# A change to a kernel

A Trainium2 kernel in raw Bass. Each change is traced through the code before it is run; then its result is given, and at the end why.

## The inputs

From the reference program:

~~~python
kernel_name = 'mk_vit_tower_d1_tok_img1024_r4_778d4a'
~~~

The reference program's inputs, by name, type and shape:

~~~text
x: float32 [128, 3, 96, 96]
L0_tok_pixel_masks: float32 [4, 1, 168, 168]
L0_tok_conv_w: float32 [256, 3, 14, 14]
L0_tok_class_emb: float32 [256]
L0_tok_la_ln_q_g: float32 [256]
L0_tok_la_ln_q_b: float32 [256]
L0_tok_la_wq: float32 [256, 256]
L0_tok_la_ln_kv_g: float32 [256]
L0_tok_la_ln_kv_b: float32 [256]
L0_tok_la_wkv: float32 [256, 512]
L0_tok_la_proj_w: float32 [256, 256]
L0_tok_la_proj_b: float32 [256]
L0_tok_ga_ln_q_g: float32 [256]
L0_tok_ga_ln_q_b: float32 [256]
L0_tok_ga_wq: float32 [256, 256]
L0_tok_ga_ln_kv_g: float32 [256]
L0_tok_ga_ln_kv_b: float32 [256]
L0_tok_ga_wkv: float32 [256, 512]
L0_tok_ga_proj_w: float32 [256, 256]
L0_tok_ga_proj_b: float32 [256]
L0_tok_mod_w: float32 [256, 256]
L0_tok_mod_b: float32 [256]
L0_attn_ln_g: float32 [256]
L0_attn_ln_b: float32 [256]
L0_attn_f_in_w: float32 [1024, 256]
L0_attn_f_conv_w: float32 [512, 4]
L0_attn_f_conv_b: float32 [512]
L0_attn_f_xproj_w: float32 [48, 512]
L0_attn_f_dt_w: float32 [512, 16]
L0_attn_f_dt_b: float32 [512]
L0_attn_f_A_log: float32 [512, 16]
L0_attn_f_D_skip: float32 [512]
L0_attn_f_out_w: float32 [256, 512]
L0_attn_b_in_w: float32 [1024, 256]
L0_attn_b_conv_w: float32 [512, 4]
L0_attn_b_conv_b: float32 [512]
L0_attn_b_xproj_w: float32 [48, 512]
L0_attn_b_dt_w: float32 [512, 16]
L0_attn_b_dt_b: float32 [512]
L0_attn_b_A_log: float32 [512, 16]
L0_attn_b_D_skip: float32 [512]
L0_attn_b_out_w: float32 [256, 512]
L0_ffn_gate_w: float32 [8, 256]
L0_ffn_expert_w: float32 [8, 256, 256]
~~~

## The kernel

This version passes the check below. Parts that the changes do not touch are left out, as marked.

~~~python
from contextlib import ExitStack
import concourse.bass as bass
from concourse import mybir
ALU = mybir.AluOpType
ACT = mybir.ActivationFunctionType
AX = mybir.AxisListType
F32 = mybir.dt.float32
BF16 = mybir.dt.bfloat16
B, C, H, DH = 128, 256, 8, 32
P = 128
CH = C // P
W4, K9 = 4, 9
# ... lines 13 to 18 left out
L, DI, NS, R = 5, 512, 16, 16
ST = L - 1
DC = DI // P
NX = R + 2 * NS
GB = P // NS
NG = B // GB
E8 = 8
EPS = 1e-5
# ... lines 27 to 39 left out
class Chain:
    def __init__(self, eng, sem, base=0):
        self.eng, self.sem, self.base, self.n = eng, sem, base, 0
    def link(self, ins):
        ins.then_inc(self.sem, 1)
        self.n += 1
        self.eng.wait_ge(self.sem, self.base + self.n)
    def mark(self, ins):
        ins.then_inc(self.sem, 1)
        self.n += 1
        return self.n
    def upto(self, n):
        self.eng.wait_ge(self.sem, self.base + n)
def tower(nc, a, out):
    top = ExitStack()
    with top:
        def sb(name, shape, dt=F32, ctx=top):
            return ctx.enter_context(nc.sbuf_tensor(name, shape, dt))
        def sem(name):
            return top.enter_context(nc.semaphore(name))
        ps = top.enter_context(nc.psum_tensor("ps", [P, 8 * 512], F32))
        def bank(n, lo=0, hi=512, p=P):
            return ps[0:p, n * 512 + lo:n * 512 + hi]
        ident = sb("ident", [P, P])
        mhalf = sb("mhalf", [P, 16])
# ... lines 65 to 70 left out
        gatew = sb("gatew", [P, CH, E8])
        hbuf = sb("hbuf", [P, L, C])
# ... lines 73 to 150 left out
        PREP = [("q", 6, 2), ("kv", 7, 3), ("gkv", 7, 7), ("gq", 7, 7)]
# ... lines 152 to 161 left out
        with nc.Block() as block:
            @block.sync
            def _(sp):
                def load_x(w, c):
                    src = a["xT"][:, w * WT + c * EN:w * WT + (c + 1) * EN]
                    sp.dma_start(xbuf[:, w % 2, 0:KC - 1, c * EN:(c + 1) * EN],
                                 src[0:(KC - 1) * P].rearrange("(k p) n -> p k n", p=P)).then_inc(x_landed[w % 2][c], 16)
                    sp.dma_start(xbuf[0:KL, w % 2, KC - 1, c * EN:(c + 1) * EN],
                                 src[(KC - 1) * P:KP]).then_inc(x_landed[w % 2][c], 16)
                for k in range(KC):
                    if k % 2 == 0:
                        load_x_tile(sp, k)
                    else:
                        load_conv_tile(sp, k)
                load_x(0, 1)
                load_x(0, 2)
                sp.dma_start(cols[:, :], a["vec_cols"]).then_inc(s_vec, 16)
                sp.dma_start(sel[:, :, :], a["sel"].rearrange("k (d m) -> k d m", d=2)).then_inc(s_vec, 16)
                sp.dma_start(wall[:, :, :], a["wall"].rearrange("(h p) n -> p h n", p=P)).then_inc(s_wall, 16)
                for c in range(EC):
                    load_x(1, c)
                sp.dma_start(rows[:, :], a["vec_rows"].to_broadcast([P, NVR])).then_inc(s_proj, 16)
                for n, name in enumerate(["la_proj_w", "ga_proj_w", "mod_w"]):
                    sp.dma_start(projw[:, n], a[name].rearrange("(h p) n -> p h n", p=P)).then_inc(s_proj, 16)
                for w in (2, 3):
                    sp.wait_ge(emb_ready, 6 * (w - 1))
                    for c in range(EC):
                        load_x(w, c)
                for d in range(2):
                    sp.dma_start(inw[:, d], a["in_wT"][d].rearrange("(h p) n -> p h n", p=P)).then_inc(s_late, 16)
                    sp.dma_start(xpw[:, d], a["xproj_wT"][d].rearrange("(c p) n -> p c n", p=P)).then_inc(s_late, 16)
                    for g in range(GB):
                        sp.dma_start(expA[g * NS:(g + 1) * NS, d], a["A_logT"][d]).then_inc(s_late, 16)
                sp.dma_start(gatew[:, :, :], a["gate_wT"].rearrange("(h p) n -> p h n", p=P)).then_inc(s_late, 16)
                sp.wait_ge(s_dtz, 1)
                for d in range(2):
                    sp.dma_start(dtw[0:R, d], a["dt_wT"][d]).then_inc(s_late, 16)
                    sp.dma_start(dtw[32:33, d], a["dt_b"][d]).then_inc(s_late, 16)
                sp.wait_ge(s_late, 16 * (2 * (2 + GB) + 1 + 4))
            @block.gpsimd
            def _(pool):
                pool.memset(ident[:, :], 0.0).then_inc(s_const, 1)
                pool.memset(maskb[:, :, :], 0.0).then_inc(s_const, 1)
                pool.memset(mhalf[:, :], -0.5).then_inc(s_const, 1)
                pool.wait_ge(s_const, 3)
                pool.affine_select(out=ident[:, :], in_=ident[:, :], compare_op=ALU.not_equal, fill=1.0, base=0,
                                   pattern=[[-1, P]], channel_multiplier=1).then_inc(s_const, 1)
                pool.memset(dtw[:, :, :], 0.0).then_inc(s_dtz, 1)
                pool.wait_ge(s_const, 4)
                for j in range(NG):
                    pool.tensor_tensor(maskb[:, :, :], maskb[:, :, :],
                                       ident[:, j * GB:(j + 1) * GB].unsqueeze(2).to_broadcast([P, GB, NS]),
                                       ALU.add).then_inc(s_const, 1)
                    pool.wait_ge(s_const, 5 + j)
                pool.wait_ge(s_vec, 32)
                pool.tensor_copy(selb[:, :, :], sel[:, :, :]).then_inc(s_const, 1)
                for w in range(W4):
                    pool.wait_ge(veps_ready, 2 * w + 1)
                    pool.tensor_tensor(rstd[:, K9:K9 + 1], veps[:, K9:K9 + 1], mhalf[:, 0:1], ALU.pow).then_inc(rstd_ready, 1)
                    pool.wait_ge(veps_ready, 2 * w + 2)
                    pool.tensor_tensor(rstd[:, 0:K9], veps[:, 0:K9], mhalf[:, 0:K9], ALU.pow).then_inc(rstd_ready, 1)
                pool.wait_ge(gve_ready, 1)
                pool.tensor_tensor(grs[:, 1:W4 + 1], gve[:, 1:W4 + 1], mhalf[:, 0:W4], ALU.pow).then_inc(grs_ready, 1)
                pool.wait_ge(gve_ready, 2)
                pool.tensor_tensor(grs[:, 0:1], gve[:, 0:1], mhalf[:, 0:1], ALU.pow).then_inc(grs_ready, 1)
                pool.wait_ge(xv_ready, 1)
                pool.tensor_tensor(xr[:, 0:W4 - 1], xv[:, 0:W4 - 1], mhalf[:, 0:W4 - 1], ALU.pow).then_inc(xr_ready, 1)
                for n in range(2):
                    t = W4 - 1 + n
                    pool.wait_ge(xv_ready, 2 + n)
                    pool.tensor_tensor(xr[:, t:t + 1], xv[:, t:t + 1], mhalf[:, 0:1], ALU.pow).then_inc(xr_ready, 1)
            @block.tensor
            def _(pe):
# ... lines 235 to 252 left out
                def offset(i):
                    s, b_, _ = PREP[i]
# ... lines 255 to 265 left out
                def mean(i):
                    s, _, b_ = PREP[i]
# ... lines 268 to 323 left out
                def keep_clock(n, b_):
                    for _ in range(n):
                        pe.matmul(bank(b_), ident[:, :], wall[:, 0, 0:512], start=True, stop=True)
# ... lines 327 to 419 left out
            def _(act):
# ... lines 421 to 428 left out
                def copy_offset(i):
                    s, b_, _ = PREP[i]
# ... lines 431 to 492 left out
            def _(dve):
# ... lines 494 to 505 left out
                def centre(i):
                    s, _, b_ = PREP[i]
# ... lines 508 to 610 left out
                def local(w):
# ... lines 612 to 617 left out
                    dve.tensor_tensor(lo[:, w % 2, :], bank(LB[w][1], 0, C), row("proj_b", C), ALU.add).then_inc(lo_ready, 1)
# ... lines 619 to 621 left out
                def token_out(w):
                    dve.wait_ge(mod_ready, w + 1)
                    dve.tensor_tensor(hbuf[:, w, :], bank(LB[w][4], 0, C), row("mod_b", C), ALU.add).then_inc(mod_copied, 1)
                def token_stats(lo_, hi_):
# ... lines 626 to 630 left out
                    dve.tensor_scalar(xv[:, lo_:hi_], xmv[:, lo_:hi_, 1], 1.0 + EPS, EPS * EPS, ALU.mult,
                                      ALU.add).then_inc(xv_ready, 1)
                def token_normed(lo_, hi_, k):
                    dve.wait_ge(xr_ready, k)
                    for t in range(lo_, hi_):
                        dve.tensor_scalar(xn[:, t, :], hbuf[:, t, :], xmv[:, t, 0:1], xr[:, t:t + 1], ALU.subtract,
                                          ALU.mult).then_inc(xn_ready, 1)
# ... lines 638 to 661 left out
                dve.tensor_scalar(gve[:, 1:W4 + 1], gmv[:, 1:W4 + 1, 1], EPS, None, ALU.add).then_inc(gve_ready, 1)
# ... lines 663 to 678 left out
                dve.tensor_scalar(gve[:, 0:1], gmv[:, 0:1, 1], EPS, None, ALU.add).then_inc(gve_ready, 1)
# ... lines 680 to 688 left out
                def by_rstd(dst, src):
                    for w in range(W4):
                        ins = dve.tensor_scalar(dst[:, w, :], src[:, w, :], grs[:, W4 - 1 - w:W4 - w], None, ALU.mult)
# ... lines 692 to 695 left out
                dve.tensor_tensor(gsc[:, :, :], gsc[:, :, :], gmx[:, :].unsqueeze(1).to_broadcast([P, W4, H]),
                                  ALU.subtract).then_inc(gsc_ready, 1)
# ... lines 698 to 704 left out
                for lo_, hi_ in ((0, 2), (2, W4)):
                    dve.tensor_tensor(prod[:, lo_:hi_, :].rearrange("p k (h d) -> p (k h) d", h=H),
                                      gkvs[:, lo_:hi_, C:2 * C].rearrange("p k (h d) -> p k h d", h=H),
                                      gex[:, lo_:hi_, :].unsqueeze(3).to_broadcast([P, hi_ - lo_, H, DH]),
                                      ALU.mult).then_inc(gag_ready, 1)
# ... lines 710 to 715 left out
                ch.link(dve.tensor_tensor(hbuf[:, W4, :], bank(7, 0, C), qn[:, :], ALU.add))
# ... lines 717 to 719 left out
        siluz = sb("siluz", [P, 2, L, DI])
        skip = sb("skip", [P, 2, L, DI])
# ... lines 722 to 728 left out
        diagD = sb("diagD", [P, 2, DC, P], ctx=pre)
# ... lines 730 to 737 left out
        xcT = sb("xcT", [P, 2, DC, L * B], ctx=pre)
# ... lines 739 to 746 left out
        outw = sb("outw", [P, 2, DC, C])
        expw = sb("expw", [P, CH, E8 * C])
        ytok = sb("ytok", [P, 2, L, DI])
# ... lines 750 to 791 left out
        def prepare_tensor(pe):
            def xi(n):
                d, c = divmod(n, DC)
# ... lines 795 to 805 left out
            def xp(d):
                for lo_, hi_ in ((0, 512), (512, L * B)):
                    for c in range(DC):
                        mm = pe.matmul(wide(XP_SLOT[d], lo_, hi_, NX), xpw[:, d, c, :], xcT[:, d, c, lo_:hi_],
                                       start=(c == 0), stop=(c == DC - 1))
                mm.then_inc(dbl_ready, 1)
            def bc(d):
                pe.wait_ge(dbl_copied, 2 * d + 2)
                for t in range(L):
                    mm = pe.transpose(wide(BC_SLOT[d], t * NX, (t + 1) * NX), dbl[:, d, t * B:(t + 1) * B],
                                      ident[0:NX, 0:NX])
                mm.then_inc(bc_ready, 1)
            def spread_c(d):
                pe.wait_ge(cd_ready, d + 1)
                for t in range(L):
                    mm = pe.transpose(wide(CD_SLOT[d], t * P, (t + 1) * P), cd[:, t, :, :].rearrange("p g n -> p (g n)"),
                                      ident[:, :])
                mm.then_inc(cdT_ready, 1)
            def xt(n):
# ... lines 825 to 827 left out
                for c in range(DC):
                    pe.transpose(wide(n % 2, c * P, (c + 1) * P), xcT[:, d, c, t * B:(t + 1) * B], ident[:, :])
                for c in range(DC):
# ... lines 831 to 844 left out
            pe.wait_ge(xc_ready, DC)
# ... lines 846 to 858 left out
            pe.wait_ge(xc_ready, 2 * DC)
# ... lines 860 to 910 left out
        def prepare_scalar(act):
# ... lines 912 to 914 left out
            def conv_begin(n):
                d, c = divmod(n, DC)
# ... lines 917 to 921 left out
            def conv_end(n):
                d, c = divmod(n, DC)
                act.wait_ge(acc_ready, n + 1)
                act.activation(xcT[:, d, c, :], acc[:, n % 2, :], ACT.Silu).then_inc(xc_ready, 1)
            def silu_z(n):
                act.wait_ge(z_ready, n + 1)
                act.activation(siluz[:, ITEMS[n][0], ITEMS[n][1], :], bank(Z_BANK[n]), ACT.Silu).then_inc(z_copied, 1)
            def copy_xp(d):
                act.wait_ge(dbl_ready, d + 1)
                act.activation(dtT[0:R, d, :], wide(XP_SLOT[d], 0, L * B, R), ACT.Copy).then_inc(dbl_copied, 1)
                act.activation(dbl[:, d, :], wide(XP_SLOT[d], 0, L * B, NX), ACT.Copy).then_inc(dbl_copied, 1)
            def copy_bc(d):
                act.wait_ge(bc_ready, d + 1)
                act.activation(bct[:, d, :, :].rearrange("p t n -> p (t n)"), wide(BC_SLOT[d], 0, L * NX),
                               ACT.Copy).then_inc(bct_ready, 1)
            def copy_cd(d):
                act.wait_ge(cdT_ready, d + 1)
                act.activation(CT[:, d, :, :], wide(CD_SLOT[d], 0, L * B), ACT.Copy).then_inc(CT_ready, 1)
            flat = bd[:, :, :, :].rearrange("p t g n -> p (t g n)")
            def b_high(d):
                act.wait_ge(bd_ready, d + 1)
                act.activation(bhi[:, d, :], flat, ACT.Copy).then_inc(bhi_ready, 1)
            def b_middle(d):
                act.wait_ge(bres_ready, d + 1)
                act.activation(bmi[:, d, :], flat, ACT.Copy).then_inc(bmi_ready, 1)
# ... lines 947 to 962 left out
            def high(n):
# ... lines 964 to 969 left out
                act.activation(pt[:, r, 0, lo_:hi_, :], du[:, q, lo_:hi_, :], ACT.Copy).then_inc(hi_ready, 1)
            def middle(n):
# ... lines 972 to 974 left out
                act.activation(pt[:, r, 1, lo_:hi_, :], res[:, q, lo_:hi_, :], ACT.Copy).then_inc(mid_ready, 1)
# ... lines 976 to 1046 left out
        def prepare_gpsimd(pool):
            pool.memset(bz[:, :], 0.0).then_inc(bz_ready, 1)
            pool.memset(dtT[:, :, :], 0.0).then_inc(dtT_set, 1)
            pool.wait_ge(dtT_set, 1)
            pool.memset(dtT[32:33, :, :], 1.0).then_inc(dtT_set, 1)
            pool.wait_ge(dtT_set, 2)
            for d in range(2):
                pool.tensor_tensor(diagD[:, d, :, :], ident[:, :].unsqueeze(1).to_broadcast([P, DC, P]),
                                   col(f"D{d}", 0, DC).unsqueeze(2).to_broadcast([P, DC, P]), ALU.mult).then_inc(diag_ready, 1)
            mask4 = maskb[:, :, :].unsqueeze(1).to_broadcast([P, L, GB, NS])
            flat = bd[:, :, :, :].rearrange("p t g n -> p (t g n)")
            def b_spread(d):
                pool.wait_ge(bct_ready, d + 1)
                if d == 1:
                    pool.wait_ge(blo_ready, 1)
                pool.tensor_tensor(bd[:, :, :, :], bct[:, d, :, R:R + NS].unsqueeze(2).to_broadcast([P, L, GB, NS]),
                                   mask4, ALU.mult).then_inc(bd_ready, 1)
            def c_spread(d):
                pool.wait_ge(bct_ready, d + 1)
                if d == 1:
                    pool.wait_ge(cdT_ready, 1)
                pool.tensor_tensor(cd[:, :, :, :], bct[:, d, :, R + NS:NX].unsqueeze(2).to_broadcast([P, L, GB, NS]),
                                   mask4, ALU.mult).then_inc(cd_ready, 1)
            def b_rest(d):
                pool.wait_ge(bhi_ready, d + 1)
                pool.wait_ge(bd_ready, d + 1)
                pool.tensor_tensor(flat, flat, bhi[:, d, :], ALU.subtract).then_inc(bres_ready, 1)
            def b_low(d):
                pool.wait_ge(bmi_ready, d + 1)
                pool.wait_ge(bres_ready, d + 1)
                pool.tensor_tensor(blo[:, d, :], flat, bmi[:, d, :], ALU.subtract).then_inc(blo_ready, 1)
            b_spread(0)
            c_spread(0)
            b_rest(0)
            b_low(0)
            c_spread(1)
            b_spread(1)
            b_rest(1)
            b_low(1)
        def prepare_vector(dve):
            ch = Chain(dve, x_chain)
            dve.sem_inc(e_free, 2)
            dve.sem_inc(bu_used, 2)
            dve.wait_ge(xnT_ready, 1)
            dve.tensor_scalar(xnT[:, 1, :], ps[:, 1024:1024 + L * B], col("ln_g", 1), col("ln_b", 1),
                              ALU.mult, ALU.add).then_inc(xnT_copied, 1)
            for n in range(2 * DC):
                d, c = divmod(n, DC)
                dve.wait_ge(acc_begun, n + 1)
                for back in range(1, 4):
# ... lines 1097 to 1100 left out
                    ins = dve.scalar_tensor_tensor(out=dst, in0=ps[:, at:at + m], scalar=col(f"cw{d}", 4 * c + 3 - back),
                                                   in1=dst, op0=ALU.mult, op1=ALU.add)
                    if back < 3:
                        ch.link(ins)
                    else:
                        ins.then_inc(acc_ready, 1)
            def c_dot_b(d):
                dve.wait_ge(bct_ready, d + 1)
                ch.link(dve.tensor_tensor(cbp[:, d, :, :], bct[:, d, :, R:R + NS], bct[:, d, :, R + NS:NX], ALU.mult))
                return ch.mark(dve.tensor_reduce(cb[:, d, :], cbp[:, d, :, :], AX.X, ALU.add))
            def lost(n):
                dve.wait_ge(one_ready, n + 1)
                dve.scalar_tensor_tensor(out=rc[:, n % NZ, :], in0=rc[:, n % NZ, :], scalar=-1.0, in1=ez[:, n % NZ, :],
                                         op0=ALU.add, op1=ALU.subtract).then_inc(lost_ready, 1)
            def above(n):
                dve.wait_ge(lost_ready, n + 1)
                dve.scalar_tensor_tensor(out=rc[:, n % NZ, :], in0=bank(DP_BANK[n]), scalar=0.0, in1=rc[:, n % NZ, :],
                                         op0=ALU.max, op1=ALU.subtract).then_inc(rc_ready, 1)
            def delta_(n):
# ... lines 1120 to 1125 left out
                dve.tensor_tensor(du[:, q, 0, :], rc[:, n % NZ, :], ez[:, n % NZ, :], ALU.add).then_inc(delta_ready, 1)
            def u_(n):
# ... lines 1128 to 1132 left out
                dve.tensor_tensor(du[:, q, 1, :], du[:, q, 0, :], wide(n % 2, 0, DI), ALU.mult).then_inc(u_ready, 1)
            def rest(n):
# ... lines 1135 to 1139 left out
                dve.tensor_tensor(res[:, q, lo_:hi_, :], du[:, q, lo_:hi_, :], pt[:, r, 0, lo_:hi_, :],
                                  ALU.subtract).then_inc(res_ready, 1)
            def skip_(n):
                d, t = ITEMS[n]
                dve.wait_ge(u_ready, n + 1)
                dve.scalar_tensor_tensor(out=skip[:, d, t, :], in0=du[:, n % 2, 1, :], scalar=cb[:, d, t:t + 1],
                                         in1=wide(n % 2, DI, 2 * DI), op0=ALU.mult, op1=ALU.add).then_inc(skip_ready, 1)
            def low(n):
# ... lines 1148 to 1150 left out
                dve.tensor_tensor(pt[:, r, 2, lo_:hi_, :], res[:, q, lo_:hi_, :], pt[:, r, 1, lo_:hi_, :],
                                  ALU.subtract).then_inc(low_ready, 1)
# ... lines 1153 to 1162 left out
            for n in range(NI):
                more = n + 5 < NI
                if n not in (4, NI - 1):
                    delta_(n + 1)
                rest(n)
                if n not in (4, NI - 1):
                    u_(n + 1)
                if more:
                    lost(n + 5)
                skip_(n)
                if more:
                    above(n + 5)
                low(n)
# ... lines 1176 to 1189 stand in the diff
        bu_ready, bu_used = sem("bu_ready"), sem("bu_used")
        m2_done, m3_done, m4_done = sem("m2_done"), sem("m3_done"), sem("m4_done")
        s3_ready, h3_copied = sem("s3_ready"), sem("h3_copied")
        c_staged, padded, y_zeroed = sem("c_staged"), sem("padded"), sem("y_zeroed")
        y_done = [sem(f"y_done{k}") for k in range(2)]
        y_copied = [sem(f"y_copied{k}") for k in range(2)]
        y_stored = [sem(f"y_stored{k}") for k in range(2)]
        NPAIR = NG // 2
        W_ALL = 16 * 2 * E8
        def da_at(q, j):
# ... lines 1200 to 1202 left out
        def need(eng, s_, n):
            if not isinstance(n, int) or n > 0:
                eng.wait_ge(s_, n)
        def token(s_, d):
            return s_ if d == 0 else L - 1 - s_
        def pairs(eng, body):
            body(0, True, False)
            with eng.Fori(1, NPAIR - 1) as i:
# ... lines 1211 to 1225 left out
        def prepare_sync(sp):
# ... lines 1227 to 1252 left out
            sp.wait_ge(xc_ready, 2 * DC)
# ... lines 1254 to 1270 left out
        def scan_sync(sp):
            def store_y(g, k):
                sp.wait_ge(y_copied[k], g + 1)
                sp.dma_start(yscr[bass.ds(g, 1), k], yst[0:NY, k, :]).then_inc(y_stored[k], 16)
            def gather_y(k):
                sp.wait_ge(y_stored[k], 16 * (NG - 1))
                for j in range(4):
                    d, s_ = j % 2, 2 * k + 1 + j // 2
                    t = token(s_, d)
                    sp.dma_start(ytok[0:(NG - 1) * GB, d, t, :],
                                 yscr[0:NG - 1, k, 32 * j:32 * j + GB, :]).then_inc(y_landed[t], 16)
            def last_y(k):
                sp.wait_ge(y_copied[k], NG)
                for j in (2, 3, 0, 1):
                    d, s_ = j % 2, 2 * k + 1 + j // 2
                    t = token(s_, d)
                    sp.dma_start(ytok[(NG - 1) * GB:B, d, t, :],
                                 yst[32 * j:32 * j + GB, k, :]).then_inc(y_landed[t], 16)
            def load_outw(k):
                sp.dma_start(outw[:, :, :, :].rearrange("p d c n -> p (d c) n")[:, bass.ds(k, 1), :],
                             a["out_wT"].rearrange("d (c p) n -> p (d c) n", p=P)[:, bass.ds(k, 1), :]).then_inc(w_landed, 16)
            def load_expw(k):
                sp.dma_start(expw[:, :, bass.ds(k * C, C)],
                             a["expert_wT"].rearrange("(h p) n -> p h n", p=P)[:, :, bass.ds(k * C, C)]).then_inc(w_landed, 16)
            def body(i, first, last):
# ... lines 1296 to 1298 left out
                if last:
                    for k in (E8 - 2, E8 - 1):
# ... lines 1301 to 1319 left out
            sp.wait_ge(w_landed, W_ALL)
        def scan_tensor(pe):
            def spread_delta(g, q, j):
                o = (j // 2) * DI
                pe.wait_ge(e_free, 8 * g + j + 1)
                pe.matmul(bank(j % 2), selb[:, j % 2, :], drows[:, q, o:o + DI],
                          start=True, stop=True).then_inc(e_ready, 1)
            def b_times_u(g, q, j):
                o = (j % 2) * L + token(j // 2, j % 2)
                v = (j // 2) * DI
                if j < 6:
                    pe.wait_ge(bu_used, 6 * g + j + 1)
# ... lines 1332 to 1339 left out
            def add_decayed(g, q, d):
                pe.wait_ge(m3_done, 2 * g + d + 1)
                pe.matmul(bank(4 + d), ident[:, :], gb_at(q, 4 + d), start=False, stop=True,
                          skip_group_check=True).then_inc(s3_ready, 1)
            def outputs(g, q, k):
                need(pe, y_copied[k], g)
                if isinstance(g, int) and g == 0:
                    pe.wait_ge(y_zeroed, 1)
                if k == 0:
                    pe.wait_ge(c_staged, g + 1)
                    pe.wait_ge(bu_used, 2 + 6 * g + 2)
                    pe.wait_ge(m2_done, 2 * g + 2)
                else:
                    pe.wait_ge(m4_done, 2 * g + 2)
# ... lines 1354 to 1370 left out
            def body(i, first, last):
                for q in range(2):
# ... lines 1373 to 1393 left out
                        b_times_u(g + 1, 1 - q, 1)
                        spread_delta(g + 1, 1 - q, 2)
                        spread_delta(g + 1, 1 - q, 3)
                    if not (first and q == 0):
                        outputs(g - 1, 1 - q, 1)
                    if after:
                        spread_delta(g + 1, 1 - q, 4)
                        b_times_u(g + 1, 1 - q, 2)
                        b_times_u(g + 1, 1 - q, 3)
# ... lines 1403 to 1418 stand in the diff
                act.activation(da_at(q, j), da_at(q, j), ACT.Exp, scale=-1.0).then_inc(da_ready, 1)
            def copy_y(g, k):
                act.wait_ge(y_done[k], g + 1)
                act.wait_ge(y_stored[k], 16 * g)
                act.activation(yst[0:NY, k, :], bank(6 + k, p=NY), ACT.Copy).then_inc(y_copied[k], 1)
            def stage_c(g, q):
                need(act, y_done[1], g - 1)
                act.activation(cst[:, q, :, :, :].rearrange("p d t b -> p (d t) b"),
                               CT[:, :, :, bass.ds(g * GB, GB)].rearrange("p d t b -> p (d t) b"),
                               ACT.Copy).then_inc(c_staged, 1)
            def copy_state(g, d):
                act.wait_ge(s3_ready, 2 * g + d + 1)
                need(act, m4_done, 2 * g + d - 1)
                act.activation(hb[:, 2, d, :], bank(4 + d), ACT.Copy).then_inc(h3_copied, 1)
            for j in range(4):
                exponential(0, 0, j)
            def body(i, first, last):
                for q in range(2):
# ... lines 1437 to 1445 left out
                    copy_y(g, 0)
# ... lines 1447 to 1449 left out
                    if not (first and q == 0):
                        copy_y(g - 1, 1)
# ... lines 1452 to 1455 left out
            copy_y(NG - 1, 1)
        def scan_gpsimd(pool):
            pool.wait_ge(xc_ready, 2 * DC)
            pool.wait_ge(bc_ready, 2)
            for q in range(2):
                pool.memset(drows[0:KS // 2, q, :], 0.0).then_inc(padded, 1)
            def decayed(g, q, s_, d):
                j = 2 * (s_ - 1) + d
                pool.wait_ge(da_ready, 8 * g + j + 1)
                if s_ == 4:
                    pool.wait_ge(h3_copied, 2 * g + d + 1)
                else:
                    pool.wait_ge(bu_used, 2 + 6 * g + j + 1)
                if s_ == 2:
                    need(pool, y_done[0], g)
                elif s_ == 3:
                    need(pool, y_done[1], g - 1)
                else:
                    need(pool, y_done[1], g)
                pool.tensor_tensor(gb_at(q, j), da_at(q, j), hb[:, s_ - 2, d, :],
                                   ALU.mult).then_inc({2: m2_done, 3: m3_done, 4: m4_done}[s_], 1)
            def body(i, first, last):
                for q in range(2):
                    g = 2 * i + q
                    for d in range(2):
                        decayed(g, q, 2, d)
                    if not (first and q == 0):
                        for d in range(2):
                            decayed(g - 1, 1 - q, 4, d)
                    for d in range(2):
                        decayed(g, q, 3, d)
            pairs(pool, body)
        def scan_vector(dve):
# ... lines 1489 to 1492 left out
            def argument(g, q, j):
# ... lines 1494 to 1498 left out
                elif j >= 6:
                    need(dve, m4_done, 2 * g + j - 9)
                dve.tensor_tensor(da_at(q, j), bank(j % 2), expA[:, j % 2, :], ALU.mult).then_inc(e_free, 1)
            def decayed_1(g, q, d):
# ... lines 1503 to 1506 left out
                dve.tensor_tensor(gb[:, d, :], da[:, d, :], bank(2 + d), ALU.mult).then_inc(bu_used, 1)
            def state(g, q, s_, d):
                j = 2 * s_ + d
                dve.wait_ge(bu_ready, 6 * g + j + 1)
                if s_ == 1:
                    need(dve, m2_done, 2 * g + d - 1)
                    dve.wait_ge(bu_used, 2 + 6 * g + d + 1)
# ... lines 1514 to 1516 left out
                dve.tensor_tensor(hb[:, s_ - 1, d, :], gb[:, 2 * (s_ - 1) + d, :], bank(2 + d),
                                  ALU.add).then_inc(bu_used, 1)
# ... lines 1519 to 1538 left out
                        for d in range(2):
                            decayed_1(g + 1, 1 - q, d)
                        argument(g + 1, 1 - q, 3)
                        for d in range(2):
                            state(g + 1, 1 - q, 1, d)
            pairs(dve, body)
            for d in range(2):
                dve.wait_ge(s3_ready, 2 * (NG - 1) + d + 1)
                dve.wait_ge(da_ready, 8 * (NG - 1) + 6 + d + 1)
# ... lines 1548 to 1579 stand in the diff
        h1 = sb("h1", [P, L, C], ctx=fin)
        xf = sb("xf", [P, L, C], ctx=fin)
        mo = sb("mo", [P, L, C], ctx=fin)
        xfT = sb("xfT", [P, 2, CH, P], ctx=fin)
        fst = sb("fst", [P, L, 6], ctx=fin)
        fmv = sb("fmv", [P, L, 2], ctx=fin)
        fve = sb("fve", [P, L], ctx=fin)
        frs = sb("frs", [P, L], ctx=fin)
        eid = sb("eid", [P, E8], ctx=fin)
        gsco = sb("gsco", [P, L, E8], ctx=fin)
        gtop = sb("gtop", [P, L, E8], ctx=fin)
        gidx = sb("gidx", [P, L, E8], mybir.dt.uint32, ctx=fin)
        gidf = sb("gidf", [P, L], ctx=fin)
        hot = sb("hot", [P, L, E8], ctx=fin)
        ygt_ready, ygt_copied = sem("ygt_ready"), sem("ygt_copied")
        o_ready, h1_ready, fve_ready, frs_ready, xf_ready = (sem("o_ready"), sem("h1_ready"), sem("fve_ready"),
                                                             sem("frs_ready"), sem("xf_ready"))
# ... lines 1597 to 1757 stand in the diff
    g = {k: np.asarray(v) for k, v in x.items()}
    im = g["x"][:, :, :84, :84].reshape(B, 3, 2, 3, 14, 2, 3, 14)
    xT = im.transpose(1, 4, 7, 2, 5, 3, 6, 0).reshape(KP, W4 * WT)
    t = "L0_tok_"
    m = ["L0_attn_f_", "L0_attn_b_"]
    def halves(v):
        return v.reshape(-1, P).T
    def taps(v):
        return v.reshape(DC, P, 4).transpose(1, 0, 2).reshape(P, DC * 4)
# ... lines 1767 to 1780 left out
    arrays = {
# ... lines 1782 to 1786 left out
        "gate_wT": g["L0_ffn_gate_w"].T, "expert_wT": g["L0_ffn_expert_w"].transpose(2, 0, 1).reshape(C, E8 * C),
# ... lines 1788 to 1801 left out
~~~

## The check

Each version is built for the chip and then run in the instruction-level simulator with its race detector on. The run must end, and the outputs must be finite and agree with the reference within bounds. A version can fail by a data race, a semaphore race, a deadlock, NaN or inf, wrong values, a read of memory that it has not written, or a refusal by the build. The simulator fills memory that was never written with NaN and refuses most reads of bytes that still belong to an earlier tile.

## Change 1, to the kernel above

~~~diff
--- before.py
+++ after.py
@@ -1176,14 +1176,15 @@
                 if n == 4:
                     delta_(5)
                     u_(5)
-        w_landed, sum_done, gated_done = sem("w_landed"), sem("sum_done"), sem("gated_done")
+        w_landed, first_summed, sum_done, gated_done = (sem("w_landed"), sem("first_summed"), sem("sum_done"),
+                                                       sem("gated_done"))
         y_landed = [sem(f"y_landed{t}") for t in range(L)]
         ORDER = [2, 0, 4, 1, 3]
         NIL = ((0, 0), (L - 1, 1))
-        def y_sum(eng, d, t):
+        def y_sum(eng, d, t, done):
             if (t, d) not in NIL:
                 eng.wait_ge(y_landed[t], 32 if t in (0, L - 1) else 64)
-                eng.tensor_tensor(skip[:, d, t, :], skip[:, d, t, :], ytok[:, d, t, :], ALU.add).then_inc(sum_done, 1)
+                eng.tensor_tensor(skip[:, d, t, :], skip[:, d, t, :], ytok[:, d, t, :], ALU.add).then_inc(done, 1)
         d_landed = [sem(f"d_landed{q}") for q in range(2)]
         u_landed = [sem(f"u_landed{q}") for q in range(2)]
         e_ready, e_free, da_ready = sem("e_ready"), sem("e_free"), sem("da_ready")
@@ -1403,16 +1404,9 @@
                     add_decayed(g, q, 0)
                     if after:
                         spread_delta(g + 1, 1 - q, 5)
-            def keep_clock(n):
-                for _ in range(n):
-                    pe.matmul(bank(0), ident[:, :], expw[:, 0, 0:512], start=True, stop=True)
             pairs(pe, body)
             add_decayed(NG - 1, 1, 1)
-            pe.wait_ge(w_landed, W_ALL)
-            pe.wait_ge(e_free, 2 + 8 * NG)
-            keep_clock(6)
             outputs(NG - 1, 1, 1)
-            keep_clock(3)
         def scan_scalar(act):
             def exponential(g, q, j):
                 act.wait_ge(e_free, 2 + 8 * g + j + 1)
@@ -1548,32 +1542,11 @@
                 dve.wait_ge(y_done[1], NG - 1)
                 dve.tensor_tensor(gb_at(1, 6 + d), da_at(1, 6 + d), bank(4 + d), ALU.mult).then_inc(m4_done, 1)
             for d in range(2):
-                y_sum(dve, d, ORDER[0])
-            dve.wait_ge(sum_done, 2)
+                y_sum(dve, d, ORDER[0], first_summed)
+            dve.wait_ge(first_summed, 2)
             for d in range(2):
                 dve.tensor_tensor(skip[:, d, ORDER[0], :], skip[:, d, ORDER[0], :], siluz[:, d, ORDER[0], :],
                                   ALU.mult).then_inc(gated_done, 1)
-        with nc.Block() as block:
-            @block.tensor
-            def _(pe):
-                prepare_tensor(pe)
-                scan_tensor(pe)
-            @block.scalar
-            def _(act):
-                prepare_scalar(act)
-                scan_scalar(act)
-            @block.gpsimd
-            def _(pool):
-                prepare_gpsimd(pool)
-                scan_gpsimd(pool)
-            @block.vector
-            def _(dve):
-                prepare_vector(dve)
-                scan_vector(dve)
-            @block.sync
-            def _(sp):
-                prepare_sync(sp)
-                scan_sync(sp)
         scn.close()
         fin = ExitStack()
         ygT = sb("ygT", [P, 2, 2, DC, P], ctx=fin)
@@ -1597,161 +1570,186 @@
         xt5_ready, xt5_copied, gate_ready, gate_read = sem("xt5_ready"), sem("xt5_copied"), sem("gate_ready"), sem("gate_read")
         ex5_ready, ex5_used, mo_ready, o_stored, f_chain = (sem("ex5_ready"), sem("ex5_used"), sem("mo_ready"),
                                                             sem("o_stored"), sem("f_chain"))
+        def finish_sync(sp):
+            for t in range(L):
+                sp.wait_ge(mo_ready, t + 1)
+                sp.dma_start(out[:, ORDER[t], :], mo[:, t, :]).then_inc(o_stored, 16)
+            sp.wait_ge(o_stored, 16 * L)
+        def finish_gpsimd(pool):
+            def root(n):
+                pool.wait_ge(fve_ready, n + 1)
+                pool.tensor_tensor(frs[:, n:n + 1], fve[:, n:n + 1], mhalf[:, 0:1], ALU.pow).then_inc(frs_ready, 1)
+            for n in range(1, L):
+                for d in range(2):
+                    y_sum(pool, d, ORDER[n], sum_done)
+                if n == 2:
+                    root(0)
+                if n == 3:
+                    root(1)
+            for n in range(2, L):
+                root(n)
+        def finish_tensor(pe):
+            def turned(n):
+                for d in range(2):
+                    pe.wait_ge(gated_done, 2 * n + d + 1)
+                    if n >= 1:
+                        pe.wait_ge(ygt_copied, 2 * n + d - 1)
+                    for c in range(DC):
+                        mm = pe.transpose(bank(d, c * P, (c + 1) * P), skip[:, d, ORDER[n], c * P:(c + 1) * P], ident[:, :])
+                    mm.then_inc(ygt_ready, 1)
+            def projected(n):
+                if n >= 2:
+                    pe.wait_ge(h1_ready, n - 1)
+                for d in range(2):
+                    pe.wait_ge(ygt_copied, 2 * n + d + 1)
+                    for c in range(DC):
+                        mm = pe.matmul(bank(2 + n % 2, 0, C), ygT[:, n % 2, d, c, :], outw[:, d, c, :],
+                                       start=(d == 0 and c == 0), stop=(d == 1 and c == DC - 1))
+                mm.then_inc(o_ready, 1)
+            def x_turned(n):
+                pe.wait_ge(xf_ready, n + 1)
+                if n >= 1:
+                    pe.wait_ge(gate_read, n)
+                for h in range(CH):
+                    mm = pe.transpose(bank(7, h * P, (h + 1) * P), xf[:, n, h * P:(h + 1) * P], ident[:, :])
+                mm.then_inc(xt5_ready, 1)
+            def experts(n):
+                pe.wait_ge(xt5_copied, n + 1)
+                for h in range(CH):
+                    mm = pe.matmul(bank(7, C, C + E8), xfT[:, n % 2, h, :], gatew[:, h, :],
+                                   start=(h == 0), stop=(h == CH - 1))
+                mm.then_inc(gate_ready, 1)
+                for k in range(E8 // 2):
+                    m = 4 * n + k
+                    if m >= 3:
+                        pe.wait_ge(ex5_used, m - 2)
+                    for h in range(CH):
+                        mm = pe.matmul(bank(4 + m % 3), xfT[:, n % 2, h, :], expw[:, h, k * 512:(k + 1) * 512],
+                                       start=(h == 0), stop=(h == CH - 1))
+                    mm.then_inc(ex5_ready, 1)
+            pe.wait_ge(e_free, 2 + 8 * NG)
+            turned(0)
+            pe.wait_ge(w_landed, W_ALL)
+            pe.wait_ge(bu_used, 2 + 6 * NG)
+            projected(0)
+            turned(1)
+            projected(1)
+            turned(2)
+            pe.wait_ge(y_copied[1], NG)
+            x_turned(0)
+            projected(2)
+            pe.wait_ge(m4_done, 2 * NG)
+            pe.wait_ge(y_copied[0], NG)
+            for n in range(L):
+                if n >= 1:
+                    x_turned(n)
+                if n >= 1 and n + 2 < L:
+                    turned(n + 2)
+                experts(n)
+                if n >= 1 and n + 2 < L:
+                    projected(n + 2)
+        def finish_scalar(act):
+            def copy_y(n):
+                for d in range(2):
+                    act.wait_ge(ygt_ready, 2 * n + d + 1)
+                    if n >= 2:
+                        act.wait_ge(o_ready, n - 1)
+                    act.activation(ygT[:, n % 2, d, :, :], bank(d), ACT.Copy).then_inc(ygt_copied, 1)
+            def copy_x(n):
+                act.wait_ge(xt5_ready, n + 1)
+                if n >= 2:
+                    act.wait_ge(ex5_ready, 4 * (n - 1))
+                act.activation(xfT[:, n % 2, :, :], bank(7, 0, C), ACT.Copy).then_inc(xt5_copied, 1)
+            for n in range(3):
+                copy_y(n)
+            copy_x(0)
+            for n in range(1, L):
+                copy_x(n)
+                if n + 2 < L:
+                    copy_y(n + 2)
+        def finish_vector(dve):
+            ch = Chain(dve, f_chain)
+            for e in range(E8):
+                ins = dve.memset(eid[:, e:e + 1], float(e))
+            ch.link(ins)
+            sums = [0]
+            def gated(n):
+                t = ORDER[n]
+                for d in range(2):
+                    if (t, d) not in NIL:
+                        sums[0] += 1
+                        dve.wait_ge(sum_done, sums[0])
+                    dve.tensor_tensor(skip[:, d, t, :], skip[:, d, t, :], siluz[:, d, t, :], ALU.mult).then_inc(gated_done, 1)
+            def mixed(n):
+                dve.wait_ge(o_ready, n + 1)
+                dve.scalar_tensor_tensor(out=h1[:, n, :], in0=bank(2 + n % 2, 0, C), scalar=0.5, in1=hbuf[:, ORDER[n], :],
+                                         op0=ALU.mult, op1=ALU.add).then_inc(h1_ready, 1)
+                dve.wait_ge(h1_ready, n + 1)
+                ch.link(dve.bn_stats(fst[:, n, :], h1[:, n, :]))
+                ch.link(dve.bn_aggr(fmv[:, n, :], fst[:, n, :]))
+                dve.tensor_scalar(fve[:, n:n + 1], fmv[:, n, 1:2], EPS, None, ALU.add).then_inc(fve_ready, 1)
+                dve.wait_ge(frs_ready, n + 1)
+                dve.tensor_scalar(xf[:, n, :], h1[:, n, :], fmv[:, n, 0:1], frs[:, n:n + 1], ALU.subtract,
+                                  ALU.mult).then_inc(xf_ready, 1)
+                dve.wait_ge(xf_ready, n + 1)
+                ch.link(dve.tensor_tensor(mo[:, n, :], h1[:, n, :], xf[:, n, :], ALU.add))
+            def chosen(n):
+                dve.wait_ge(gate_ready, n + 1)
+                dve.tensor_copy(gsco[:, n, :], bank(7, C, C + E8)).then_inc(gate_read, 1)
+                dve.wait_ge(gate_read, n + 1)
+                ch.link(dve.max(gtop[:, n, :], gsco[:, n, :]))
+                ch.link(dve.max_index(gidx[:, n, :], gtop[:, n, :], gsco[:, n, :]))
+                ch.link(dve.tensor_copy(gidf[:, n:n + 1], gidx[:, n, 0:1]))
+                ch.link(dve.tensor_scalar(hot[:, n, :], eid[:, :], gidf[:, n:n + 1], None, ALU.is_equal))
+                for k in range(E8 // 2):
+                    m = 4 * n + k
+                    dve.wait_ge(ex5_ready, m + 1)
+                    for e in range(2):
+                        ins = dve.scalar_tensor_tensor(out=mo[:, n, :], in0=bank(4 + m % 3, e * C, (e + 1) * C),
+                                                       scalar=hot[:, n, 2 * k + e:2 * k + e + 1], in1=mo[:, n, :],
+                                                       op0=ALU.mult, op1=ALU.add)
+                        if e == 0:
+                            ch.link(ins)
+                        else:
+                            ins.then_inc(ex5_used, 1)
+                            dve.wait_ge(ex5_used, m + 1)
+                dve.sem_inc(mo_ready, 1)
+            gated(1)
+            gated(2)
+            mixed(0)
+            gated(3)
+            mixed(1)
+            gated(4)
+            for n in range(L):
+                chosen(n)
+                if n + 2 < L:
+                    mixed(n + 2)
         with nc.Block() as block:
+            @block.tensor
+            def _(pe):
+                prepare_tensor(pe)
+                scan_tensor(pe)
+                finish_tensor(pe)
+            @block.scalar
+            def _(act):
+                prepare_scalar(act)
+                scan_scalar(act)
+                finish_scalar(act)
+            @block.gpsimd
+            def _(pool):
+                prepare_gpsimd(pool)
+                scan_gpsimd(pool)
+                finish_gpsimd(pool)
+            @block.vector
+            def _(dve):
+                prepare_vector(dve)
+                scan_vector(dve)
+                finish_vector(dve)
             @block.sync
             def _(sp):
-                for t in range(L):
-                    sp.wait_ge(mo_ready, t + 1)
-                    sp.dma_start(out[:, ORDER[t], :], mo[:, t, :]).then_inc(o_stored, 16)
-                sp.wait_ge(o_stored, 16 * L)
-            @block.gpsimd
-            def _(pool):
-                def root(n):
-                    pool.wait_ge(fve_ready, n + 1)
-                    pool.tensor_tensor(frs[:, n:n + 1], fve[:, n:n + 1], mhalf[:, 0:1], ALU.pow).then_inc(frs_ready, 1)
-                for n in range(1, L):
-                    for d in range(2):
-                        y_sum(pool, d, ORDER[n])
-                    if n == 2:
-                        root(0)
-                    if n == 3:
-                        root(1)
-                for n in range(2, L):
-                    root(n)
-            @block.tensor
-            def _(pe):
-                def turned(n):
-                    for d in range(2):
-                        pe.wait_ge(gated_done, 2 * n + d + 1)
-                        if n >= 1:
-                            pe.wait_ge(ygt_copied, 2 * n + d - 1)
-                        for c in range(DC):
-                            mm = pe.transpose(bank(d, c * P, (c + 1) * P), skip[:, d, ORDER[n], c * P:(c + 1) * P], ident[:, :])
-                        mm.then_inc(ygt_ready, 1)
-                def projected(n):
-                    if n >= 2:
-                        pe.wait_ge(h1_ready, n - 1)
-                    for d in range(2):
-                        pe.wait_ge(ygt_copied, 2 * n + d + 1)
-                        for c in range(DC):
-                            mm = pe.matmul(bank(2 + n % 2, 0, C), ygT[:, n % 2, d, c, :], outw[:, d, c, :],
-                                           start=(d == 0 and c == 0), stop=(d == 1 and c == DC - 1))
-                    mm.then_inc(o_ready, 1)
-                def x_turned(n):
-                    pe.wait_ge(xf_ready, n + 1)
-                    if n >= 1:
-                        pe.wait_ge(gate_read, n)
-                    for h in range(CH):
-                        mm = pe.transpose(bank(7, h * P, (h + 1) * P), xf[:, n, h * P:(h + 1) * P], ident[:, :])
-                    mm.then_inc(xt5_ready, 1)
-                def experts(n):
-                    pe.wait_ge(xt5_copied, n + 1)
-                    for h in range(CH):
-                        mm = pe.matmul(bank(7, C, C + E8), xfT[:, n % 2, h, :], gatew[:, h, :],
-                                       start=(h == 0), stop=(h == CH - 1))
-                    mm.then_inc(gate_ready, 1)
-                    for k in range(E8 // 2):
-                        m = 4 * n + k
-                        if m >= 3:
-                            pe.wait_ge(ex5_used, m - 2)
-                        for h in range(CH):
-                            mm = pe.matmul(bank(4 + m % 3), xfT[:, n % 2, h, :], expw[:, h, k * 512:(k + 1) * 512],
-                                           start=(h == 0), stop=(h == CH - 1))
-                        mm.then_inc(ex5_ready, 1)
-                pe.wait_ge(w_landed, W_ALL)
-                turned(0)
-                projected(0)
-                turned(1)
-                projected(1)
-                turned(2)
-                x_turned(0)
-                projected(2)
-                for n in range(L):
-                    if n >= 1:
-                        x_turned(n)
-                    if n >= 1 and n + 2 < L:
-                        turned(n + 2)
-                    experts(n)
-                    if n >= 1 and n + 2 < L:
-                        projected(n + 2)
-            @block.scalar
-            def _(act):
-                def copy_y(n):
-                    for d in range(2):
-                        act.wait_ge(ygt_ready, 2 * n + d + 1)
-                        if n >= 2:
-                            act.wait_ge(o_ready, n - 1)
-                        act.activation(ygT[:, n % 2, d, :, :], bank(d), ACT.Copy).then_inc(ygt_copied, 1)
-                def copy_x(n):
-                    act.wait_ge(xt5_ready, n + 1)
-                    if n >= 2:
-                        act.wait_ge(ex5_ready, 4 * (n - 1))
-                    act.activation(xfT[:, n % 2, :, :], bank(7, 0, C), ACT.Copy).then_inc(xt5_copied, 1)
-                for n in range(3):
-                    copy_y(n)
-                copy_x(0)
-                for n in range(1, L):
-                    copy_x(n)
-                    if n + 2 < L:
-                        copy_y(n + 2)
-            @block.vector
-            def _(dve):
-                ch = Chain(dve, f_chain)
-                for e in range(E8):
-                    ins = dve.memset(eid[:, e:e + 1], float(e))
-                ch.link(ins)
-                sums = [2]
-                def gated(n):
-                    t = ORDER[n]
-                    for d in range(2):
-                        if (t, d) not in NIL:
-                            sums[0] += 1
-                            dve.wait_ge(sum_done, sums[0])
-                        dve.tensor_tensor(skip[:, d, t, :], skip[:, d, t, :], siluz[:, d, t, :], ALU.mult).then_inc(gated_done, 1)
-                def mixed(n):
-                    dve.wait_ge(o_ready, n + 1)
-                    dve.scalar_tensor_tensor(out=h1[:, n, :], in0=bank(2 + n % 2, 0, C), scalar=0.5, in1=hbuf[:, ORDER[n], :],
-                                             op0=ALU.mult, op1=ALU.add).then_inc(h1_ready, 1)
-                    dve.wait_ge(h1_ready, n + 1)
-                    ch.link(dve.bn_stats(fst[:, n, :], h1[:, n, :]))
-                    ch.link(dve.bn_aggr(fmv[:, n, :], fst[:, n, :]))
-                    dve.tensor_scalar(fve[:, n:n + 1], fmv[:, n, 1:2], EPS, None, ALU.add).then_inc(fve_ready, 1)
-                    dve.wait_ge(frs_ready, n + 1)
-                    dve.tensor_scalar(xf[:, n, :], h1[:, n, :], fmv[:, n, 0:1], frs[:, n:n + 1], ALU.subtract,
-                                      ALU.mult).then_inc(xf_ready, 1)
-                    dve.wait_ge(xf_ready, n + 1)
-                    ch.link(dve.tensor_tensor(mo[:, n, :], h1[:, n, :], xf[:, n, :], ALU.add))
-                def chosen(n):
-                    dve.wait_ge(gate_ready, n + 1)
-                    dve.tensor_copy(gsco[:, n, :], bank(7, C, C + E8)).then_inc(gate_read, 1)
-                    dve.wait_ge(gate_read, n + 1)
-                    ch.link(dve.max(gtop[:, n, :], gsco[:, n, :]))
-                    ch.link(dve.max_index(gidx[:, n, :], gtop[:, n, :], gsco[:, n, :]))
-                    ch.link(dve.tensor_copy(gidf[:, n:n + 1], gidx[:, n, 0:1]))
-                    ch.link(dve.tensor_scalar(hot[:, n, :], eid[:, :], gidf[:, n:n + 1], None, ALU.is_equal))
-                    for k in range(E8 // 2):
-                        m = 4 * n + k
-                        dve.wait_ge(ex5_ready, m + 1)
-                        for e in range(2):
-                            ins = dve.scalar_tensor_tensor(out=mo[:, n, :], in0=bank(4 + m % 3, e * C, (e + 1) * C),
-                                                           scalar=hot[:, n, 2 * k + e:2 * k + e + 1], in1=mo[:, n, :],
-                                                           op0=ALU.mult, op1=ALU.add)
-                            if e == 0:
-                                ch.link(ins)
-                            else:
-                                ins.then_inc(ex5_used, 1)
-                                dve.wait_ge(ex5_used, m + 1)
-                    dve.sem_inc(mo_ready, 1)
-                gated(1)
-                gated(2)
-                mixed(0)
-                gated(3)
-                mixed(1)
-                gated(4)
-                for n in range(L):
-                    chosen(n)
-                    if n + 2 < L:
-                        mixed(n + 2)
+                prepare_sync(sp)
+                scan_sync(sp)
+                finish_sync(sp)
         fin.close()
 def lay_out(x):
     import numpy as np
~~~

### Trace

1. The hunks, in diff order.
- The sems hunk adds `first_summed` and gives `y_sum` a `done` argument.
- The scan_tensor hunk removes the inner `keep_clock`, its `w_landed` and `e_free` waits, and the dummy matmuls on bank 0.
- The scan_vector hunk makes the first two sums count on `first_summed`. It also removes the whole Block that ran prepare and scan, so `scn.close()` now comes before any of that code is emitted.
- The last hunk turns the finish bodies into functions called after prepare and scan in one Block. `sums` goes from `[2]` to `[0]`. PE gains waits on `e_free`, `bu_used`, `y_copied[1]`, `m4_done` and `y_copied[0]`, and `w_landed` moves after `turned(0)`.

2. `first_summed` and `sum_done`. ORDER[0] is t=2, which is not in NIL, so DVE increments `first_summed` twice and waits for 2. Pool alone increments `sum_done`. Its order is (0,1), (4,0), (1,0), (1,1), (3,0), (3,1), six in all. DVE `gated(1)` skips (0,0) and waits 1; `gated(2)` does (4,0) and waits 2, then skips (4,1); `gated(3)` waits 3 and 4; `gated(4)` waits 5 and 6. Each count names one sum. Had both engines kept `sum_done`, two Pool sums could have met DVE's wait for 2; the separate name removes that.

3. `gated_done`. Only DVE increments it: 2 in scan_vector, then 2 per `gated`. PE `turned(n)` waits 2n+d+1. The last, n=4, d=1, waits 10, and 10 increments exist.

4. Removed waits. `pe.wait_ge(w_landed, W_ALL)` protected expw for the dummy matmuls, which are gone. outw is first read in `projected(0)`, after the moved wait; expw is first read in `experts(0)`, later still. W_ALL = 16*2*8 = 256, for sixteen DMAs of 16. The `e_free` wait reappears before `turned(0)`. `outputs(NG-1,1,1)` writes bank 7 and has its own `m4_done` wait of 2*NG.

5. Banks 0 and 1, with NG = 128/8 = 16. Could `turned(0)` write bank 0 while DVE `argument` reads it? `e_free` begins at 2 and rises 8 per group, so 2+8*16 = 130 means every argument has completed. Bank 0/1 reads by ACT come later, through `ygt_ready`.

6. Banks 2 and 3. `bu_used` begins at 2. Each group adds two `decayed_1`, two `state(...,1,...)` and two for state 2, which is 6. The PE wait for 98 precedes `projected(0)`, and j<6 in `b_times_u` agrees with that count. From n=2 on, `h1_ready` protects reuse.

7. Bank 7. The last ACT scan read is `copy_y(NG-1,1)`, giving `y_copied[1]` = 16. PE waits for that before `x_turned(0)`. Later reuse is held by `gate_read`, and the copies by the PE/ACT pair `xt5_ready` and `xt5_copied`.

8. Banks 4, 5 and 6. `experts(0)` writes bank 4+m%3 for m=0..3. Pool gives 2 `m4_done` for each of groups 0..14, which is 30, and DVE gives 2 for the last; PE waits 32. Those DVE operations are the last printed reads of banks 4+d. Any ACT `copy_state` lies before ACT's last `copy_y` in its strict FIFO, so `y_copied[1]` covers it too. Bank 6 is covered by `y_copied[0]` = 16. The PSUM side is complete.

9. Deadlock. Could PE block in `turned(0)` while DVE needs PE? The gates need y_landed[2] = 64. That takes gather and last_y for k=0, s_=2, d=0 and 1: four DMAs of 16. They depend on `y_copied[0]` and `y_stored[0]`, from earlier PE work. Pool's `y_sum` for t=0 needs 32: two DMAs from k=1, the second of which follows `outputs(NG-1,1,1)`, issued before `turned(0)`. `root(0)` sits after Pool's sums of ORDER[2]; `mixed(0)` needs `frs_ready` 1 and follows `gated(2)`, which needs only those sums. `root(1)` is after ORDER[3], and `gated(3)` precedes `mixed(1)`. No cycle appears. SP reaches `finish_sync` only after its loads are done.

10. ytok and skip. Pool now sums in the same Block that produced skip. `y_landed[t]` follows `y_copied`, after `y_done` of group 15, whose inputs come from DVE scan work behind every `skip_` in DVE's FIFO. siluz is read by DVE much later than `z_copied`, and the printed chain through PE and ACT orders it.

11. SBUF reuse. Closing `scn` before emission only frees addresses; fin tensors may take bytes that scan code still uses, and the barrier between the Blocks is gone. fin takes ygT 8 KiB, h1, xf and mo 5 KiB each, xfT 2 KiB, then small tensors, eid among them. Which scan tensors lie beneath is in left-out lines.
- ygT: ACT writes it after `ygt_ready`. PE matmuls start and complete in order, so `outputs(15,1,1)` has finished reading. The DMA read of yst half 1 by `last_y(1)` is unordered.
- h1[0], xf[0], mo[0], fst, fmv: these follow `o_ready` and `gated(2)`, so y_landed[0] and [4] have arrived. The `last_y(1)` transfers for j=0 and 1 (t=3 and t=1) have no such wait.
- frs: written after Pool's t=0 and t=4 sums, with the same remainder.
- eid: DVE memsets it right after its own first gating, with no wait on `outputs(15,1,1)`. The DVE `m4_done` operations are ahead of it, and Pool's last scan work is behind `s3_ready`, but PE may still be reading gb or cst.

12. Does any of these overlaps really exist? eid starts just over 25 KiB into fin. If eid falls on da or row buffers, whose last readers precede the memset, it is safe; if it falls on gb, cst or yst it can race. The printed lines do not place them. The earlier pre/scan sharing within one Block, guarded for instance by `pool.wait_ge(bc_ready, 2)` before the drows memset, shows that tensor use after a close is workable, and proves nothing about this layout.

13. Operands. The finish bodies moved unchanged; Pool touches only SBUF, and all PSUM reads are by ACT and DVE. The new chain uses `f_chain`, distinct from `x_chain`. Only one semaphore is added.

14. Weighing. Counts, banks and progress all close. The riskiest new access is the eid memset, with the early fin writes beside `last_y(1)` next; what closes PSUM is `pe.wait_ge(m4_done, 2 * NG)` and its companions, while SBUF aliasing rests on unseen allocation. No printed line establishes a fault, so a pass is forecast, with a data race as the main alternative.

Verdict before the run: it passes the check (chance of passing: 60 in 100).

### Result

The version passed the check. It also gave the right result on a Trainium2 chip.

## Why change 1 passed

A near version failed with a semaphore race:

~~~text
SemaphoreRace: Pool (I-3170) increments semaphore 208:sum_done from 2 to 3 and is not ordered after DVE (I-3829)'s wait for it >= 2, which can be met by DVE (I-3825) (incremented it to 1), DVE (I-3827) (incremented it to 2) and also by DVE (I-3825) (incremented it to 1) and this update: on hardware the wait may pass after either.
~~~

From that version to this one:

~~~diff
--- before.py
+++ after.py
@@ -1177,12 +1177,13 @@
                     delta_(5)
                     u_(5)
-        w_landed, sum_done, gated_done = sem("w_landed"), sem("sum_done"), sem("gated_done")
+        w_landed, first_summed, sum_done, gated_done = (sem("w_landed"), sem("first_summed"), sem("sum_done"),
+                                                       sem("gated_done"))
         y_landed = [sem(f"y_landed{t}") for t in range(L)]
         ORDER = [2, 0, 4, 1, 3]
         NIL = ((0, 0), (L - 1, 1))
-        def y_sum(eng, d, t):
+        def y_sum(eng, d, t, done):
             if (t, d) not in NIL:
                 eng.wait_ge(y_landed[t], 32 if t in (0, L - 1) else 64)
-                eng.tensor_tensor(skip[:, d, t, :], skip[:, d, t, :], ytok[:, d, t, :], ALU.add).then_inc(sum_done, 1)
+                eng.tensor_tensor(skip[:, d, t, :], skip[:, d, t, :], ytok[:, d, t, :], ALU.add).then_inc(done, 1)
         d_landed = [sem(f"d_landed{q}") for q in range(2)]
         u_landed = [sem(f"u_landed{q}") for q in range(2)]
@@ -1542,6 +1543,6 @@
                 dve.tensor_tensor(gb_at(1, 6 + d), da_at(1, 6 + d), bank(4 + d), ALU.mult).then_inc(m4_done, 1)
             for d in range(2):
-                y_sum(dve, d, ORDER[0])
-            dve.wait_ge(sum_done, 2)
+                y_sum(dve, d, ORDER[0], first_summed)
+            dve.wait_ge(first_summed, 2)
             for d in range(2):
                 dve.tensor_tensor(skip[:, d, ORDER[0], :], skip[:, d, ORDER[0], :], siluz[:, d, ORDER[0], :],
@@ -1581,5 +1582,5 @@
             for n in range(1, L):
                 for d in range(2):
-                    y_sum(pool, d, ORDER[n])
+                    y_sum(pool, d, ORDER[n], sum_done)
                 if n == 2:
                     root(0)
@@ -1672,5 +1673,5 @@
                 ins = dve.memset(eid[:, e:e + 1], float(e))
             ch.link(ins)
-            sums = [2]
+            sums = [0]
             def gated(n):
                 t = ORDER[n]
~~~

The merge into one Block removes the boundary that kept DVE's two sums of `ORDER[0]` apart from Pool's sums. Pool now enters `finish_gpsimd` straight after its scan. Its first real sum, t=0 with d=1, waits only for `y_landed[0]` at 32, and nothing orders that against DVE's `y_landed[2]` sums.

In the near version both engines incremented `sum_done`, and DVE waited for 2 before multiplying by `siluz`. The message says that wait could be met by the two DVE updates or by the first of them plus Pool's. The second DVE add could then still be unfinished when the multiply reads its sum. The Trainium skill's VectorE page says that program order does not make such a read after write safe.

`y_sum(dve, d, ORDER[0], first_summed)` and `dve.wait_ge(first_summed, 2)` close this: only DVE's two sums increment that semaphore. Pool alone raises `sum_done`, six times, and `sums = [0]` makes DVE wait for 1 to 6, each naming one Pool sum. In the original kernel the Block boundary protected the shared counter.

The deciding rule is that an increment which a wait does not count, but which could meet it in place of one that it counts, must be ordered after that wait or after the increments that it counts. The PSUM waits that the change adds to PE, such as `pe.wait_ge(m4_done, 2 * NG)`, close the bank reuse; the near version's error does not test them.

The trace in hindsight. The forecast was right, and step 2 reached the deciding point: each semaphore has one incrementing engine. It pictured two Pool sums meeting the wait; the message names one DVE update plus one Pool update.

Step 13 is false in "The finish bodies moved unchanged": `sums` went from `[2]` to `[0]`, `y_sum` gained an argument, and PE gained waits on `e_free`, `bu_used`, `y_copied[1]`, `m4_done` and `y_copied[0]`, as step 1 lists.

The other counts recompute: 10, 256, 130, 98, 32, 64 and 32. Steps 11 and 12 rested on the left-out scan layout. The detector found no race there in this build, and the chip gave the right result, but no printed line explains the placement of `eid` or the early `fin` writes.

To carry over. When Blocks are merged, look for any semaphore that one engine raised before the old boundary and another raises after it. Unless the later increments are ordered after the earlier wait, or after the increments that it counts, give each engine its own semaphore and recount the waits from the new base.
